# A change to a kernel

A Trainium2 kernel in raw Bass. Each change is traced through the code before it is run; then its result is given, and at the end why.

## The inputs

From the reference program:

~~~python
kernel_name = 'mk_seq_postln_d1_jaxref_r4_957358'
_drawn_inputs = setup_inputs
def setup_inputs(seed: int=0):
    np.random.seed(seed)
    _w = jnp.asarray
    def _L0_attn_setup():
        import jax, jax.numpy as jnp
        import numpy as np
        N_HEAD = 16
        def _rope_cos_sin(T, D):
            half = D // 2
            i = jnp.arange(half, dtype=jnp.float32)
            alpha = 1.0 / 10000.0 ** (2.0 * i / D)
            ang = jnp.arange(T, dtype=jnp.float32)[:, None] * alpha
            return (jnp.cos(ang), jnp.sin(ang))
        def _apply_rope(t, cos, sin):
            half = t.shape[-1] // 2
            xr, xi = (t[..., :half], t[..., half:])
            return jnp.concatenate([xr * cos - xi * sin, xr * sin + xi * cos], axis=-1)
        key = jax.random.key(seed)
        ks = jax.random.split(key, 5)
        B, T, C = (4, 512, 256)
        s = 0.02
        x = jax.random.normal(ks[0], (B, T, C), jnp.float32)
        wq = jax.random.normal(ks[1], (C, C), jnp.float32) * s
        wk = jax.random.normal(ks[2], (C, C), jnp.float32) * s
        wv = jax.random.normal(ks[3], (C, C), jnp.float32) * s
        wp = jax.random.normal(ks[4], (C, C), jnp.float32) * s
        zb = jnp.zeros((C,), jnp.float32)
        return {'x': x, 'wq': wq, 'bq': zb, 'wk': wk, 'bk': zb, 'wv': wv, 'bv': zb, 'wp': wp, 'bp': zb}
    _L0_attn_in = _L0_attn_setup()
    def _L0_ffn_setup():
        import jax, jax.numpy as jnp
        import numpy as np
        TOP_K = 8
        NUM_EXPERTS = 32
        HIDDEN = 256
        EXPERT_DIM = 128
        key = jax.random.key(seed)
        k1, k2, k3, k4 = jax.random.split(key, 4)
        hidden_states = jax.random.normal(k1, (1, 512, HIDDEN), dtype=jnp.float32)
        gate_w = jax.random.normal(k2, (NUM_EXPERTS, HIDDEN), dtype=jnp.float32) * 0.02
        gate_up_w = jax.random.normal(k3, (NUM_EXPERTS, 2 * EXPERT_DIM, HIDDEN), dtype=jnp.float32) * 0.02
        down_w = jax.random.normal(k4, (NUM_EXPERTS, HIDDEN, EXPERT_DIM), dtype=jnp.float32) * 0.02
        return {'hidden_states': hidden_states, 'gate_w': gate_w, 'gate_up_w': gate_up_w, 'down_w': down_w}
    _L0_ffn_in = _L0_ffn_setup()
    _d = {'L0_attn_x': _L0_attn_in['x'], 'L0_attn_wq': _L0_attn_in['wq'], 'L0_attn_bq': _L0_attn_in['bq'], 'L0_attn_wk': _L0_attn_in['wk'], 'L0_attn_bk': _L0_attn_in['bk'], 'L0_attn_wv': _L0_attn_in['wv'], 'L0_attn_bv': _L0_attn_in['bv'], 'L0_attn_wp': _L0_attn_in['wp'], 'L0_attn_bp': _L0_attn_in['bp'], 'L0_ffn_gate_w': _L0_ffn_in['gate_w'], 'L0_ffn_gate_up_w': _L0_ffn_in['gate_up_w'], 'L0_ffn_down_w': _L0_ffn_in['down_w']}
    _x0 = _d['L0_attn_x']
    _d['L0_attn_x'] = jax.random.normal(jax.random.fold_in(jax.random.key(seed), 1), (16, 512, 256), dtype=_x0.dtype)
    del _x0
    return _d
def setup_inputs(seed=0):
    import zlib
    import numpy as np
    out = dict(_drawn_inputs(seed))
    spreads = {'L0_attn_bq': (0.0, 0.8),
     'L0_attn_bk': (0.0, 0.8),
     'L0_attn_bv': (0.0, 0.1),
     'L0_attn_bp': (0.0, 0.1)}
    factors = {'L0_attn_wq': 8.0,
     'L0_attn_wk': 8.0,
     'L0_attn_wv': 4.666,
     'L0_ffn_gate_w': 8.0,
     'L0_ffn_gate_up_w': 8.0,
     'L0_ffn_down_w': 8.0}
    for name, (base, spread) in spreads.items():
        noise = np.random.default_rng([zlib.crc32(name.encode()), seed]).standard_normal(out[name].shape)
        drawn = base * np.exp(spread * noise) if base else spread * noise
        out[name] = jnp.asarray(drawn.astype(out[name].dtype))
    for name, factor in factors.items():
        out[name] = (out[name] * factor).astype(out[name].dtype)
    return out
~~~

## The kernel

This version passes the check below. Parts that the changes do not touch are left out, as marked.

~~~python
from contextlib import ExitStack
import numpy as np
import concourse.bass as bass
import concourse.mybir as mybir
F32 = mybir.dt.float32
BF16 = mybir.dt.bfloat16
F16 = mybir.dt.float16
I32 = mybir.dt.int32
ALU = mybir.AluOpType
ACT = mybir.ActivationFunctionType
AX = mybir.AxisListType
P = 128
B, T, C = 16, 512, 256
H, D = 16, 16
E, F, TOPK = 32, 128, 8
NT = T // P
NC = C // P
NQ = H // 4
# ... lines 19 to 21 left out
KS = 6 * D
KX = KS + 3
DV = D + 1
VW = NT * H * DV + D
MUNITS = [(3, h, 1) for h in range(4)] + [(2, h, 1) for h in range(4)] + [(1, 0, 2), (1, 2, 2), (0, 0, 4)]
# ... lines 27 to 34 stand in the diff
SLOT_REC_IN = 10
SLOT_NUM = 14
# ... lines 37 to 43 stand in the diff
SLOT_RANK = 28
SLOT_WEIGHTS = (29, 30)
SLOT_TABLE = 31
SLOT_TABLE_OUT = 1
# ... lines 48 to 57 stand in the diff
GMAX = max(hi - lo for lo, hi in GROUPS)
RS = [(hi - lo) * T + BLK for lo, hi in GROUPS]
NDUMMY = 32
NROW = [E * rs + NDUMMY * BLK for rs in RS]
MB = GMAX * T // BLK
# ... lines 63 to 71 left out
NACC = 4
NREG = 8
RT = 11
VT = 7
# ... lines 76 to 82 left out
    for (lo, hi), (first, last) in zip(GROUPS, COMBINE):
# ... lines 84 to 88 left out
GROUP_OF = [g for g in range(NG) for _ in range(NSLOT[g])]
def batch_group(b):
    return [g for g, (lo, hi) in enumerate(GROUPS) if lo <= b < hi][0]
def table_of(i):
    return [g for g, (lo, hi) in enumerate(GROUPS) if hi == i]
def y_bank(n):
# ... lines 95 to 100 stand in the diff
    n = NQ * i + e // LE
    if n < E:
        return 0, n
    return (1, n - E) if n - E < 22 else None
def odd_plan():
    bank, at = {}, [0]
    def take(i, *job):
        bank[job] = 6 if i >= B else 4 + at[0] % 3
        at[0] += 1
    for kc in range(NC):
        take(0, "x", 0, kc)
    for n in range(2):
        for half in range(2):
            take(0, "qk", 0, n, half)
# ... lines 115 to 122 stand in the diff
            end, nxt = 1 <= i <= B, i <= B - 2
            for place in range(3):
                if place == 0 and e == SLOT_TABLE_OUT and table_of(i - 1):
                    take(i, "table", i - 1)
                if place == 1:
# ... lines 128 to 135 left out
                    if e in SLOT_PROJECT and end:
                        take(i, "project", i - 1, SLOT_PROJECT.index(e))
                    if e in SLOT_X1 and end:
                        take(i, "x1", i - 1, SLOT_X1.index(e))
                    if e == SLOT_ROUTER and end:
# ... lines 141 to 152 stand in the diff
                    take(i, "gu", p + E * stage - 1)
                    take(i, "dn", p + E * stage - 1)
                if stage == 1 and p in (2, 3):
                    take(i, "fin", p - 2)
    return bank
ODD_BANK = odd_plan()
def odd_bank(*job):
    return ODD_BANK[job]
def build(nc, x, wq, bq, wk, bk, wv, bv, wp, bp, gate_w, gate_up_w, down_w,
          cos_t, sin_t, ident_h, mask_h, route_h, zeros_h, out, NB=B):
    parts_dram = nc.dram_tensor("qk_parts", [B, 2, H * KS, T], BF16, kind="Internal").ap()
    att_dram = nc.dram_tensor("attention", [B, H, 2, D, T], F32, kind="Internal").ap()
    x1_dram = nc.dram_tensor("x1_scratch", [B, T, C], F32, kind="Internal").ap()
    rec_dram = nc.dram_tensor("reciprocals", [B, H, T], F32, kind="Internal").ap()
    xsort = [nc.dram_tensor(f"x_sorted{k}", [NROW[k], 2 * C], F16, kind="Internal").ap() for k in range(NG)]
    ysort = [nc.dram_tensor(f"y_sorted{k}", [NROW[k], C], I32, kind="Internal").ap() for k in range(NG)]
    with ExitStack() as ctx:
        def sb(name, shape, dt=F32):
            return ctx.enter_context(nc.sbuf_tensor(name, shape, dt))
        def sem(name):
            return ctx.enter_context(nc.semaphore(name))
# ... lines 174 to 177 left out
        wkT = sb("wkT", [P, NC, C])
        wvT = sb("wvT", [P, NC, C])
        wpT = sb("wpT", [P, NC, C])
        gateT = sb("gateT", [P, NC, E])
        cosT = sb("cosT", [P, T])
# ... lines 183 to 190 stand in the diff
        maskq = sb("maskq", [P, P], BF16)
        maskk = sb("maskk", [P, P], BF16)
        before = sb("before", [P, P], BF16)
        ones = sb("ones", [P, P], BF16)
        mgh = sb("mgh", [P, E])
        tiny = sb("tiny", [P, 48])
# ... lines 197 to 202 stand in the diff
        jcol, m256 = [route[:, k:k + 1] for k in range(2)], route[:, 2 + NG * E:2 + NG * E + MB]
        base0 = [route[:, 2 + g * E:2 + (g + 1) * E] for g in range(NG)]
        qs = sb("qs", [P, 3, 4, T], BF16)
        ks = sb("ks", [P, 3, 4, T], BF16)
        vx = sb("vx", [P, 2 * VW])
# ... lines 208 to 211 left out
        ynum = sb("ynum", [P, NC, T])
        den = sb("den", [P, H * T // P])
        qf = sb("qf", [P, 2, T])
        pbuf = sb("pbuf", [P, 2, 3, T], BF16)
# ... lines 216 to 219 left out
        mrow = sb("mrow", [12, T], BF16)
        x1 = sb("x1", [P, NT, C])
# ... lines 222 to 225 left out
        mv = sb("mv", [P, NT, 2])
# ... lines 227 to 261 left out
        ps = ctx.enter_context(nc.psum_tensor("ps", [P, 8, 512], F32))
        BANK_G, BANK_U, BANK_ST, BANK_PV, BANK_X = (0, 1), (2, 3), 0, 7, (4, 5)
        s_cst = sem("s_cst")
        s_wnat = sem("s_wnat")
        s_row = [sem("s_row0"), sem("s_row1")]
        s_drow = [sem("s_drow0"), sem("s_drow1")]
        s_set = sem("s_set")
        s_wT = sem("s_wT"); s_wev = sem("s_wev")
        s_sv = sem("s_sv"); s_mid = sem("s_mid")
        s_scl = sem("s_scl"); s_str = sem("s_str"); s_shi = sem("s_shi"); s_slo = sem("s_slo")
        s_mm = sem("s_mm"); s_dtr = sem("s_dtr"); s_dev = sem("s_dev"); s_dm = sem("s_dm")
# ... lines 273 to 279 stand in the diff
        s_mt = sem("s_mt"); s_mr = sem("s_mr")
# ... lines 281 to 288 stand in the diff
        s_tcomp = sem("s_tcomp"); s_ttr = sem("s_ttr"); s_tab = sem("s_tab")
        s_hi = sem("s_hi"); s_lo = sem("s_lo")
        s_xs = [sem(f"s_xs{k}") for k in range(NXR)]
        s_xt = sem("s_xt"); s_xe = sem("s_xe")
        s_g = sem("s_g"); s_u = sem("s_u"); s_d = sem("s_d")
        s_th = sem("s_th"); s_t1 = sem("s_t1"); s_t2 = sem("s_t2"); s_hh = sem("s_hh"); s_h = sem("s_h")
        s_yc = [sem("s_yc0"), sem("s_yc1")]
        s_ys = [sem("s_ys0"), sem("s_ys1")]
        s_yg = [sem(f"s_yg{k}") for k in range(NYG)]
# ... lines 298 to 306 stand in the diff
                eng.wait_ge(s, value)
        def has(i, lo, hi):
            return lo <= i <= hi
# ... lines 310 to 326 left out
        def value_columns(r, t, h):
            at = r * VW + t * H * DV + h * DV
# ... lines 329 to 350 left out
        def _(sp):
            for dst, src in ((ident[:, :], ident_h), (cosT[:, :], cos_t), (sinT[:, :], sin_t)):
                sp.dma_start(dst, src).then_inc(s_cst, 16)
# ... lines 354 to 361 stand in the diff
            for n, src in enumerate((wq, wk)):
                for r in range(2):
                    sp.dma_start(x1T[:, n, r * C:(r + 1) * C],
                                 src.rearrange("(h r j) c -> r h j c", h=H, r=2)[r]).then_inc(s_wnat, 16)
# ... lines 366 to 396 left out
            def reciprocals_in(b):
# ... lines 398 to 401 left out
                for c in range(NC):
                    src = rec_dram[b][8 * c:8 * c + 8, :].rearrange("h (o t) -> h o t", o=1).to_broadcast([8, D, T])
# ... lines 404 to 409 left out
            def write_parts(b, n):
                runs = (((0, 3, 0), (3, 2, 0), (5, 1, 0)), ((0, 3, 0), (3, 2, 1), (5, 1, 2)))[n]
                wait(sp, s_pp, 2 * b + n + 1)
                dst = parts_dram[b, n].rearrange("(p r a) t -> r p a t", r=2, a=6)
                for half in range(2):
                    for at, count, part in runs:
                        src = pbuf[:, half, part:part + count, :] if n == 0 else \
                            pbuf[:, half, part:part + 1, :].to_broadcast([P, count, T])
                        sp.dma_start(dst[half][:, at:at + count, :], src).then_inc(s_qkw, 16)
# ... lines 419 to 429 left out
            def block_in(n):
# ... lines 431 to 439 left out
                src = xsort[g][bass.ds(x_row(n), BLK), :].rearrange("(p m) c -> p m c", m=2)
                sp.dma_start(xnat[:, n % NXR, :, :], src).then_inc(s_xs[n % NXR], 16)
            def block_out(n):
                wait(sp, s_yc[n % 2], n // 2 + 1)
                dst = ysort[GROUP_OF[n // 2]][bass.ds(y_row(n), BLK), :].rearrange("(p m) c -> p m c", m=2)
# ... lines 445 to 477 left out
            for i in range(NB):
                nxt = has(i, 0, NB - 2)
                for e in range(STEPS):
                    m, k = NQ * i + e // LE, e % LE
                    if k == 0 and m + 2 < NQ * NB:
# ... lines 483 to 490 stand in the diff
            for n in range(6):
                block_in(n)
# ... lines 493 to 513 left out
            rows_out(B * NT - 1)
            for r in range(NACC):
                sp.wait_ge(s_os[r], 16 * B * NT // NACC)
        @block.gpsimd
        def _(pool):
# ... lines 519 to 555 stand in the diff
                    wait(pool, s_idx, b + 1)
                    wait(pool, s_lo, b + 1)
                for k in range(TOPK):
                    at = idx[:, b, t * TOPK + k:t * TOPK + k + 1]
                    pool.indirect_dma_start(xsort[g][:, :], bass.IndirectOffsetOnAxis(ap=at, axis=0),
                                            xhl[:, t, :], None).then_inc(s_scat, 16)
            def gather(n):
# ... lines 563 to 570 left out
                at = idx[:, b, t * TOPK + k:t * TOPK + k + 1]
# ... lines 572 to 581 left out
            pool.wait_ge(s_set, N_SET)
            for i in range(NB + 2):
                for e in range(STEPS):
                    if e == 0 and i >= 2:
# ... lines 586 to 602 stand in the diff
            for n in range(B * NT * TOPK):
                gather(n)
                if n % TOPK == 6 and n >= 2 * TOPK - 2:
                    last_rsqrt(n // TOPK - 1)
            last_rsqrt(B * NT - 1)
        @block.tensor
        def _(pe):
            mmul = nc.tensor.matmul
            class Odd:
                last = {}
                def take(self, s, value, *job):
                    k = odd_bank(*job)
                    if k in self.last:
                        wait(pe, *self.last[k])
                    self.last[k] = (s, value)
                    return k
            odd = Odd()
# ... lines 620 to 625 left out
            pe.wait_ge(s_set, N_SET)
            for n, m in enumerate((0, 1)):
                xpose4(n, lambda k: x1T[:, m, (k % 2) * C + (k // 2) * P:(k % 2) * C + (k // 2) * P + P]).then_inc(s_wT, 1)
            for n, nat in enumerate((wv_nat, wp_nat)):
                xpose4(2 + n, lambda k: nat[:, k % 2, (k // 2) * P:(k // 2) * P + P]).then_inc(s_wT, 1)
            for n in range(2):
# ... lines 632 to 637 stand in the diff
                    pe.wait_ge(s_scl, 2 * n + 2)
                    k = odd.take(s_slo, n + 1, "gu", n)
                    xpose4(k, lambda j: rows_gu(n % 2)[:, j % 2, (j // 2) * P:(j // 2) * P + P]).then_inc(s_str, 1)
                    pe.wait_ge(s_drow[n % 2], 16 * (n // 2 + 1))
                    k = odd.take(s_dev, 2 * n + 2, "dn", n)
# ... lines 643 to 645 left out
                if stage == 1 and e in (2, 3):
# ... lines 647 to 652 left out
                    src = (mxd, rwide)[e - 2]
# ... lines 654 to 660 left out
            def p1_qk(b, n, half):
# ... lines 662 to 667 left out
                last.then_inc(s_p1q, 1)
            def p1_v(b, v):
                wait(pe, s_xT, 2 * b + 2)
                k = odd.take(s_vx, 2 * b + v + 1, "v", b, v)
                for m in range(2):
                    t = 2 * v + m
                    for kc in range(NC):
# ... lines 675 to 696 stand in the diff
                last.then_inc(s_mt, 1)
            def score(i, g, k, a):
                m = NQ * i + g
# ... lines 700 to 707 left out
            def pv(i, g, s):
                wait(pe, s_exp, 64 * i + 16 * g + 4 * s + 4)
                if g == 0 and s == 0:
                    wait(pe, s_vx, 2 * (i + 1))
                if s == 0:
                    wait(pe, s_yv, NQ * i + g)
                for j in range(4):
                    last = mmul(ps[32 * j:32 * j + 32, BANK_PV, s * P:T], value_columns(i % 2, s, 4 * g + j),
                                pT[s % 2][:, j, 0:T - s * P],
# ... lines 717 to 729 stand in the diff
                k = odd.take(s_x1T, 2 * b + kc + 1, "x1", b, kc)
                xpose4(k, lambda n: x1[:, n, kc * P:(kc + 1) * P]).then_inc(s_x1t, 1)
# ... lines 732 to 739 left out
            def rank(b):
# ... lines 741 to 743 left out
                for n in range(NT + 1):
                    src = mk[:, NT - n:2 * NT + 1 - n, :].rearrange("p t e -> p (t e)")
# ... lines 746 to 813 left out
            def odd_job(i, e, place):
                end, nxt = has(i, 1, NB), has(i, 0, NB - 2)
# ... lines 816 to 818 left out
                if place == 1:
# ... lines 820 to 827 left out
                    if e in SLOT_PROJECT and end:
                        project(i - 1, SLOT_PROJECT.index(e))
                    if e in SLOT_X1 and end:
                        x1_transpose(i - 1, SLOT_X1.index(e))
                    if e == SLOT_ROUTER and end:
# ... lines 833 to 845 stand in the diff
                for half in range(2):
                    p1_qk(0, n, half)
# ... lines 848 to 855 stand in the diff
                    score(i, g, k, 0)
# ... lines 857 to 885 left out
        def _(act):
            def actv(o, i, f, **k):
                return nc.scalar.activation(o, i, f, **k)
# ... lines 889 to 894 left out
            def scale_rows(stage, e):
                n = e + E * stage - 1
                if 0 <= n < E:
                    act.wait_ge(s_sv, 3 * n + 3)
                    for m in range(2):
                        actv(rows_gu(n % 2)[:, m, :], rows_gu(n % 2)[:, m, :], ACT.Copy,
                             scale=rcp[:, n % 2, m:m + 1]).then_inc(s_scl, 1)
# ... lines 902 to 927 left out
            def x1_out(b, kc):
# ... lines 929 to 932 left out
                wait(act, s_x1t, 2 * b + kc + 1)
                actv(x1T[:, kc, :], ps[:, odd_bank("x1", b, kc), :], ACT.Copy).then_inc(s_x1T, 1)
# ... lines 935 to 946 stand in the diff
                wait(act, s_st, 64 * i + 16 * g + 2 * k + a + 1)
                wait(act, s_pv, 4 * NQ * i + 4 * g + s - 1)
                actv(pT[s % 2][:, h, 0:n], ps[:, BANK_ST + h, 0:n], ACT.Exp,
                     scale=float(1.0 / np.sqrt(np.float32(D)))).then_inc(s_exp, 1)
            def upper_rows(b):
                wait(act, s_x1, NT * (b + 1))
# ... lines 953 to 970 left out
            def tanh(s):
                wait(act, s_g, s + 1)
                wait(act, s_h, s - 1)
                for a in range(2):
                    actv(hf[:, s % 2, a * BLK:(a + 1) * BLK], ps[:, BANK_G[s % 2], a * BLK:(a + 1) * BLK], ACT.Tanh,
                         scale=mgh[:, bass.ds(expert(2 * s + a), 1)]).then_inc(s_th, 1)
            def upper(s):
                wait(act, s_t2, s + 1)
                wait(act, s_d, 2 * (s - 1))
                actv(hh[:, s % 2, :], hf[:, s % 2, :], ACT.Copy).then_inc(s_hh, 1)
            def rows_copy(n):
# ... lines 982 to 984 left out
                wait(act, s_ys[n % 2], 16 * (n // 2))
# ... lines 986 to 992 stand in the diff
                    g, k = e // LE, e % LE
                    if k == 1 and (g > 0 or i > 0):
                        attention_out(*((i, g - 1) if g > 0 else (i - 1, NQ - 1)))
# ... lines 996 to 1001 left out
                    if e in SLOT_X and nxt:
# ... lines 1003 to 1010 stand in the diff
                        router_exp(i - 1)
            attention_out(NB - 1, NQ - 1)
            for n in range(2):
                block_copy(n)
            for k in range(S + LAG):
# ... lines 1016 to 1020 left out
                if k < S:
# ... lines 1022 to 1027 stand in the diff
                    block_copy(2 * k + 3)
                if k >= LAG:
# ... lines 1030 to 1035 left out
        def _(dve):
# ... lines 1037 to 1040 left out
            V.tensor_copy(maskq[:, :], x1[:, 0, 0:P]).then_inc(s_set, 1)
            V.tensor_copy(maskk[:, :], x1[:, 1, 0:P]).then_inc(s_set, 1)
            V.tensor_scalar(before[:, :], x1[:, 0, 0:P], 0.0, None, ALU.is_lt).then_inc(s_set, 1)
            V.memset(ones[:, :], 1.0).then_inc(s_set, 1)
            V.memset(ks[KS:KX, :, :, :], 1.0).then_inc(s_set, 1)
            V.memset(vx[:, :], 1.0).then_inc(s_set, 1)
            V.memset(mhalf[:, :], -0.5).then_inc(s_set, 1)
# ... lines 1048 to 1054 stand in the diff
                    dve.wait_ge(s_row[r], 16 * (e // 2 + 1))
                    V.tensor_reduce(mx2[:, r, :], rows_gu(r), axis=AX.X, op=ALU.max,
# ... lines 1057 to 1065 left out
            def prepare(stage, e):
# ... lines 1067 to 1095 left out
                if stage == 1 and 0 <= n < E // 2:
                    dve.wait_ge(s_dhi, n + 1)
                    V.tensor_tensor(dn[:, 2 * n:2 * n + 2, 1, :], scaled(n % 2), dn[:, 2 * n:2 * n + 2, 0, :],
                                    ALU.subtract).then_inc(s_dlo, 1)
            def rope(b, n, half):
                wait(dve, s_pp, 2 * b + n)
                if n == 0:
                    wait(dve, s_prj, 2 * (b - 2))
                bias = (bqc, bkc)[n]
                wait(dve, s_p1q, 4 * b + 2 * n + half + 1)
# ... lines 1106 to 1131 stand in the diff
                wait(dve, s_spl2, at + 2)
                V.tensor_copy(mp[:, :, 1, :], mr[:, :, :]).then_inc(s_spl2, 1)
                wait(dve, s_spl2, at + 3)
                V.tensor_tensor(mp[:, :, 2, :], mr[:, :, :], mp[:, :, 1, :], ALU.subtract).then_inc(s_spl, 1)
            def router_in(b):
                wait(dve, s_gt, b + 1)
                V.tensor_copy(lg[:, :, :], ps[:, odd_bank("router", b), 0:NT * E].rearrange("p (t e) -> p t e", t=NT)).then_inc(s_rt, 1)
            def router_choice(b, part):
                at = RT * b
# ... lines 1141 to 1148 left out
            def router_mask(b):
                at = RT * b
# ... lines 1151 to 1154 left out
            def rank_in(b):
                wait(dve, s_rank, b + 1)
                wait(dve, s_tcomp, TB[len([1 for lo, hi in GROUPS if hi <= b])])
                at = VT * b
# ... lines 1159 to 1169 left out
            def router_weights(b, part):
# ... lines 1171 to 1181 left out
                else:
# ... lines 1183 to 1185 left out
                    place = pos8[:, :, :].rearrange("p t (k o) -> p t k o", o=1).to_broadcast([P, NT, TOPK, E])
# ... lines 1187 to 1189 left out
            def block_table(g):
# ... lines 1191 to 1204 left out
                for k in range(5):
                    src, dst = cum[k % 2], cum[1 - k % 2]
# ... lines 1207 to 1221 left out
            def table_out(g):
                wait(dve, s_ttr, g + 1)
                V.tensor_copy(tab[:, 2 * SLOT0[g]:2 * SLOT0[g + 1]], ps[0:3, odd_bank("table", GROUPS[g][1]), 0:2 * NSLOT[g]]).then_inc(s_tab, 1)
# ... lines 1225 to 1231 stand in the diff
                tiles = range(2 * v, 2 * v + 2)
                wait(dve, s_ln1, LN * b + 2)
                for t in tiles:
                    V.bn_stats(st[:, t, :], x1[:, t, :]).then_inc(s_ln1, 1)
# ... lines 1236 to 1241 stand in the diff
            def gated(s):
                wait(dve, s_th, 2 * s + 2)
                V.scalar_tensor_tensor(out=hf[:, s % 2, :], in0=hf[:, s % 2, :], scalar=1.0, in1=ps[:, BANK_G[s % 2], :],
                                       op0=ALU.add, op1=ALU.mult).then_inc(s_t1, 1)
# ... lines 1246 to 1279 left out
            def last_stats(q):
                a, at = acc[:, q % NACC, :], 4 * q
# ... lines 1282 to 1300 left out
            def odd_job(i, e, place):
                end, nxt = has(i, 1, NB), has(i, 0, NB - 2)
# ... lines 1303 to 1305 left out
                if place == 1:
                    if e in SLOT_Q and nxt:
# ... lines 1308 to 1351 stand in the diff
                if e == SLOT_DIVIDE:
                    for c in range(NC):
# ... lines 1354 to 1359 stand in the diff
                    lower_rows(i - 1)
                    router_mask(i - 1)
                if e in SLOT_WEIGHTS:
                    router_weights(i - 1, SLOT_WEIGHTS.index(e))
                if e == SLOT_TABLE:
                    for t in table_of(i):
                        block_table(t)
            for i in range(NB):
# ... lines 1368 to 1373 stand in the diff
                        measure(*prep_step(i, e))
                    if e > 0 and prep_step(i, e - 1):
# ... lines 1376 to 1425 left out
~~~

## The check

Each version is built for the chip and then run in the instruction-level simulator with its race detector on. The run must end, and the outputs must be finite and agree with the reference within bounds. A version can fail by a data race, a semaphore race, a deadlock, NaN or inf, wrong values, a read of memory that it has not written, or a refusal by the build. The simulator fills memory that was never written with NaN and refuses most reads of bytes that still belong to an earlier tile. The race detector takes semaphore waits and drains, with what follows from them, as order. Queue order serves between TensorE's matmuls and transposes, except in the row-tile case below; on another engine it does not order a compute instruction's write after an earlier compute instruction's read, whatever the distance. It also counts as data races, when nothing orders them, two engines on one PSUM bank and 32-partition quadrant, reads included; two matmuls from different row tiles of one tiling mode into one bank and quadrant; and two Pool instructions in which different Q7 cores both read or both write the same 16 partitions, the cores being counted from each operand's start partition. A wait on an engine's compute instruction covers its earlier compute instructions. Most reads of SBUF or PSUM bytes last written under another tensor's name are refused, padding included.

## Change 1, to the kernel above

~~~diff
--- before.py
+++ after.py
@@ -27,8 +27,9 @@
 NM = len(MUNITS)
 SLOT_X = (0, 1)
 SLOT_Q = (2, 3)
-SLOT_K = (4, 5)
-SLOT_V = (6, 7)
+SLOT_V = (5, 6)
+SLOT_K = (7, 8)
+SLOT_PARTS = ((3, 4, 5, 6), (8, 9, 10, 12))
 SLOT_DEN = 4
 SLOT_RECIP = 6
 SLOT_REC_OUT = 7
@@ -37,7 +38,7 @@
 SLOT_DIVIDE = 17
 SLOT_PROJECT = (18, 19)
 SLOT_STATS = (19, 20)
-SLOT_NORM = 20
+SLOT_NORM = (20, 21, 22)
 SLOT_X1 = (24, 25)
 SLOT_SPLIT = 26
 SLOT_ROUTER = 26
@@ -48,10 +49,11 @@
 SLOT_TAILS = 3
 STEPS = 32
 LE = STEPS // NQ
-PLACES = [(0, 0), (0, 2), (1, 0), (1, 2), (2, 0), (2, 2), (3, 0), (3, 2), (4, 0), (4, 1), (4, 2)]
+PLACES = [(4, 0), (4, 2), (5, 0), (5, 2), (6, 0), (6, 2), (7, 0), (7, 2), (0, 0), (0, 2), (1, 0)]
 MSLOT = {at: m for m, at in enumerate(PLACES)}
-SPLIT, TURN, ROWS_K = (5, 0), (5, 2), 6
-PREP_K = 6
+MHALF = 4
+SPLIT, TURN, ROWS_K = (1, 2), (2, 2), 3
+PREP_K = 2
 BLK = 256
 GROUPS = ((0, 8), (8, 13), (13, 16))
 NG = len(GROUPS)
@@ -95,6 +97,9 @@
     return (6, 7)[n % 2] if n // 2 >= TWO_Y else 7
 def y_on_vector(n):
     return n % 2 == 1 and n // 2 + LAG < COMBINE[0][0]
+def max_group(i, e):
+    n = NQ * i + e // LE + (2 if e % LE >= MHALF else 1)
+    return n if n < NQ * B else None
 def prep_step(i, e):
     if e % LE != PREP_K:
         return None
@@ -115,8 +120,11 @@
     for v in range(2):
         take(0, "v", 0, v)
     for m in range(NM):
-        take(0, "max", 0, 0, m)
-    take(0, "turn", 0, 0)
+        take(0, "max", 0, m)
+    take(0, "turn", 0)
+    for m, (k, place) in enumerate(PLACES):
+        if k >= MHALF:
+            take(0, "max", 1, m)
     for i in range(B + 2):
         for e in range(STEPS):
             g, k = e // LE, e % LE
@@ -141,12 +149,12 @@
                         take(i, "router", i - 1)
                 if place == 2 and e == SLOT_RANK and end:
                     take(i, "rank", i - 1)
-                if i < B if g < NQ - 1 else nxt:
-                    b, q = (i, g + 1) if g < NQ - 1 else (i + 1, 0)
+                n = max_group(i, e)
+                if n is not None:
                     if (k, place) in MSLOT:
-                        take(i, "max", b, q, MSLOT[k, place])
+                        take(i, "max", n, MSLOT[k, place])
                     if (k, place) == TURN:
-                        take(i, "turn", b, q)
+                        take(i, "turn", n)
             if prep_step(i, e):
                 stage, p = prep_step(i, e)
                 if p + E * stage in range(1, E + 1):
@@ -183,8 +191,8 @@
         sinT = sb("sinT", [P, T])
         bqc = sb("bqc", [P, 2])
         bkc = sb("bkc", [P, 2])
-        bv_b = sb("bv_b", [P, C])
-        bp_b = sb("bp_b", [P, C])
+        bvc = sb("bvc", [P, NC])
+        bias = sb("bias", [P, C])
         ident = sb("ident", [P, P])
         identb = sb("identb", [P, P], BF16)
         identh = sb("identh", [P, P], F16)
@@ -197,6 +205,7 @@
         tcol, st2 = [tiny[:, 0:6], tiny[:, 40:46]], tiny[:, 6:12]
         mv2, ve2, rs2 = tiny[:, 12:16].rearrange("p (r k) -> p r k", r=2), tiny[:, 16:18], tiny[:, 18:20]
         sm, ve, rs, rinv, rc = tiny[:, 20:24], tiny[:, 24:28], tiny[:, 28:32], tiny[:, 32:34], tiny[:, 34:36]
+        nb = tiny[:, 36:40]
         rcb = sb("rcb", [P, C])
         mhalf = sb("mhalf", [P, NT])
         route = sb("route", [P, 2 + NG * E + MB])
@@ -273,7 +282,7 @@
         s_fin = sem("s_fin"); s_rb = sem("s_rb"); s_rcb = sem("s_rcb")
         s_dsc = sem("s_dsc"); s_dhi = sem("s_dhi"); s_dlo = sem("s_dlo")
         s_xin = sem("s_xin"); s_p1t = sem("s_p1t"); s_xT = sem("s_xT")
-        s_p1q = sem("s_p1q"); s_rope = sem("s_rope"); s_pp = sem("s_pp"); s_pp2 = sem("s_pp2"); s_spl2 = sem("s_spl2"); s_qkw = sem("s_qkw")
+        s_p1q = sem("s_p1q"); s_rope = sem("s_rope"); s_pp = sem("s_pp"); s_rot = sem("s_rot"); s_part = sem("s_part"); s_rest = sem("s_rest"); s_spl2 = sem("s_spl2"); s_qkw = sem("s_qkw")
         s_p1v = sem("s_p1v"); s_vx = sem("s_vx")
         s_stk = [sem(f"s_stk{k}") for k in range(3)]
         s_mx = sem("s_mx"); s_red = sem("s_red"); s_spl = sem("s_spl")
@@ -281,8 +290,8 @@
         s_md = [sem(f"s_md{k}") for k in range(3)]
         s_st = sem("s_st"); s_exp = sem("s_exp"); s_pv = sem("s_pv"); s_yv = sem("s_yv")
         s_yw = sem("s_yw"); s_yd = sem("s_yd"); s_dn = sem("s_dn"); s_rw = sem("s_rw")
-        s_xr = sem("s_xr"); s_xb = sem("s_xb"); s_yn = sem("s_yn"); s_yr = sem("s_yr"); s_prj = sem("s_prj")
-        s_ln1 = sem("s_ln1"); s_rs1 = sem("s_rs1"); s_x1 = sem("s_x1"); s_x1s = sem("s_x1s")
+        s_xr = sem("s_xr"); s_yn = sem("s_yn"); s_yr = sem("s_yr"); s_prj = sem("s_prj")
+        s_ln1 = sem("s_ln1"); s_rs1 = sem("s_rs1"); s_nb = sem("s_nb"); s_bmm = sem("s_bmm"); s_bias = sem("s_bias"); s_x1 = sem("s_x1"); s_x1s = sem("s_x1s")
         s_x1t = sem("s_x1t"); s_x1T = sem("s_x1T"); s_gt = sem("s_gt"); s_ve = sem("s_ve")
         s_rt = sem("s_rt"); s_le = sem("s_le"); s_rank = sem("s_rank"); s_val = sem("s_val"); s_idx = sem("s_idx"); s_w8 = sem("s_w8")
         s_scat = sem("s_scat"); s_tail = sem("s_tail")
@@ -298,9 +307,9 @@
         s_x1r = [sem("s_x1r0"), sem("s_x1r1")]
         s_use = sem("s_use"); s_cmb = sem("s_cmb"); s_ve2 = sem("s_ve2"); s_rs2 = sem("s_rs2"); s_nrm = sem("s_nrm")
         s_os = [sem(f"s_os{k}") for k in range(NACC)]
-        N_CST = 16 * (3 + 4 + 2 + 2 + 1)
+        N_CST = 16 * (3 + 4 + 3 + 2 + 1)
         N_WNAT = 16 * (4 + 3)
-        N_SET = 12
+        N_SET = 14
         LN = 10
         def wait(eng, s, value):
             if value > 0:
@@ -354,8 +363,9 @@
             for dst, src in ((bqc, bq), (bkc, bk)):
                 for r in range(2):
                     sp.dma_start(dst[:, r:r + 1], src.rearrange("(h r j o) -> r h j o", h=H, r=2, o=1)[r]).then_inc(s_cst, 16)
-            for dst, src in ((bv_b, bv), (bp_b, bp)):
-                sp.dma_start(dst[:, :], src.rearrange("(o c) -> o c", o=1).to_broadcast([P, C])).then_inc(s_cst, 16)
+            for kc in range(NC):
+                sp.dma_start(bvc[:, kc:kc + 1], bv.rearrange("(n p o) -> n p o", p=P, o=1)[kc]).then_inc(s_cst, 16)
+            sp.dma_start(bias[:, :], bp.rearrange("(o c) -> o c", o=1).to_broadcast([P, C])).then_inc(s_cst, 16)
             sp.dma_start(x1[:, 0, 0:P], mask_h[0]).then_inc(s_cst, 16)
             sp.dma_start(x1[:, 1, 0:P], mask_h[1]).then_inc(s_cst, 16)
             sp.dma_start(route[:, :], route_h).then_inc(s_cst, 16)
@@ -483,8 +493,9 @@
                         load_stack(m + 2)
                     if k == ROWS_K and m + 1 < NQ * NB:
                         max_rows(m + 1)
-                    if e in (9, 13) and nxt:
-                        write_parts(i + 1, (9, 13).index(e))
+                    for n in range(2):
+                        if e == SLOT_PARTS[n][3] and nxt:
+                            write_parts(i + 1, n)
                     if i > 0:
                         end_of_batch(i, e)
                     tails(i, e)
@@ -519,37 +530,14 @@
             def load_x(b):
                 wait(pool, s_p1t, 2 * b)
                 pool.dma_start(xin[:, :, :], x[b].rearrange("(n p) c -> p n c", p=P)).then_inc(s_xin, 16)
-            def split_parts(b, n):
-                wait(pool, s_rope, 8 * b + 4 * n + 4)
-                nc.gpsimd.tensor_tensor(qf[:, 0, :], qf[:, 0, :], ynum[:, 0, :], ALU.subtract).then_inc(s_pp2, 1)
-                nc.gpsimd.tensor_tensor(qf[:, 1, :], qf[:, 1, :], ynum[:, 1, :], ALU.add).then_inc(s_pp2, 1)
-                wait(pool, s_pp2, 10 * b + 5 * n + 2)
-                wait(pool, s_qkw, 192 * b + 96 * n)
-                nc.gpsimd.tensor_scalar(pbuf[:, :, 0, :], qf[:, :, :], 1.0, 0.0, ALU.mult, ALU.add).then_inc(s_pp2, 1)
-                wait(pool, s_pp2, 10 * b + 5 * n + 3)
-                nc.gpsimd.tensor_tensor(qf[:, :, :], qf[:, :, :], pbuf[:, :, 0, :], ALU.subtract).then_inc(s_pp2, 1)
-                wait(pool, s_pp2, 10 * b + 5 * n + 4)
-                nc.gpsimd.tensor_scalar(pbuf[:, :, 1, :], qf[:, :, :], 1.0, 0.0, ALU.mult, ALU.add).then_inc(s_pp2, 1)
-                wait(pool, s_pp2, 10 * b + 5 * n + 5)
-                nc.gpsimd.tensor_tensor(pbuf[:, :, 2, :], qf[:, :, :], pbuf[:, :, 1, :], ALU.subtract).then_inc(s_pp, 1)
             def rsqrt(b):
                 wait(pool, s_ln1, LN * b + LN)
                 nc.gpsimd.tensor_scalar(ve[:, :], mv[:, :, 1], 1.0, EPS, ALU.mult, ALU.add).then_inc(s_ve, 1)
                 wait(pool, s_ve, b + 1)
                 nc.gpsimd.tensor_tensor(rs[:, :], ve[:, :], mhalf[:, :], ALU.pow).then_inc(s_rs1, 1)
-            def ln_norm(b):
-                wait(pool, s_rs1, b + 1)
-                for t in range(NT):
-                    nc.gpsimd.tensor_scalar(x1[:, t, :], x1[:, t, :], mv[:, t, 0:1], rs[:, t:t + 1],
-                                            ALU.subtract, ALU.mult).then_inc(s_x1, 1)
             def store_x1(b):
                 wait(pool, s_x1, NT * (b + 1))
                 pool.dma_start(x1_dram[b].rearrange("(n p) c -> p n c", p=P), x1[:, :, :]).then_inc(s_x1s, 16)
-            def residual(b):
-                wait(pool, s_xr, 16 * (b + 1))
-                nc.gpsimd.tensor_tensor(x1[:, :, :], x1[:, :, :],
-                                        bp_b[:, :].rearrange("p (o c) -> p o c", o=1).to_broadcast([P, NT, C]),
-                                        ALU.add).then_inc(s_xb, 1)
             def scatter(b, t):
                 g = batch_group(b)
                 if t == 0:
@@ -586,17 +574,11 @@
                         scatter(i - 2, 1)
                     if e == 2 and i + 2 < NB:
                         load_x(i + 2)
-                    if e == 4 and has(i, 0, NB - 2):
-                        split_parts(i + 1, 0)
-                    if e == 6 and has(i, 0, NB - 2):
-                        split_parts(i + 1, 1)
-                    if e == 13 and has(i, 1, NB):
-                        residual(i - 1)
-                    if e in (14, 17) and i >= 2:
-                        scatter(i - 2, (14, 17).index(e) + 2)
-                    if e == SLOT_NORM and has(i, 1, NB):
+                    if e in (5, 10) and i >= 2:
+                        scatter(i - 2, (5, 10).index(e) + 2)
+                    if e == SLOT_NORM[0] and has(i, 1, NB):
                         rsqrt(i - 1)
-                        ln_norm(i - 1)
+                    if e == SLOT_NORM[2] and has(i, 1, NB):
                         store_x1(i - 1)
                     if e == 29 and has(i, 1, NB):
                         scatter(i - 1, 0)
@@ -632,6 +614,9 @@
                 last = nc.tensor.transpose(ps[:, 4, n * E:(n + 1) * E], gate_nat[:, n * P:(n + 1) * P], ident[0:E, 0:E])
             last.then_inc(s_wT, 1)
             pe.wait_ge(s_wev, 5)
+            for kc in range(NC):
+                last = mmul(ps[:, BANK_PV, 0:C], x1[:, 2 + kc, 0:P], wpT[:, kc, :], start=(kc == 0), stop=(kc == NC - 1))
+            last.then_inc(s_bmm, 1)
             def prepare(stage, e):
                 n = e + E * stage - 1
                 if 0 <= n < E:
@@ -675,22 +660,21 @@
                         last = mmul(ps[:, k, m * C:(m + 1) * C], xTden[:, kc, t * P:(t + 1) * P], wvT[:, kc, :],
                                     start=(kc == 0), stop=(kc == NC - 1))
                 last.then_inc(s_p1v, 1)
-            def max_unit(b, g, m):
+            def max_unit(at, m):
                 tt, h0, nh = MUNITS[m]
-                at = NQ * b + g
                 r, n = at % 3, (tt + 1) * P
                 if m == 0:
                     wait(pe, s_stk[r], 32 * (at // 3 + 1))
-                k = odd.take(s_red, NM * NQ * b + NM * g + m + 1, "max", b, g, m)
+                k = odd.take(s_red, NM * at + m + 1, "max", at, m)
                 for a in range(nh):
                     h = h0 + a
                     mmul(ps[:, k, a * n:(a + 1) * n], qs[0:KS, r, h, tt * P:(tt + 1) * P], ks[0:KS, r, h, 0:n],
                          start=True, stop=False)
                     last = mmul(ps[:, k, a * n + tt * P:(a + 1) * n], identb[:, :], maskq[:, :], start=False, stop=True)
                 last.then_inc(s_mx, 1)
-            def max_transpose(b, g):
-                wait(pe, s_spl, 4 * b + g + 1)
-                k = odd.take(s_mr, 4 * b + g + 1, "turn", b, g)
+            def max_transpose(at):
+                wait(pe, s_spl, at + 1)
+                k = odd.take(s_mr, at + 1, "turn", at)
                 o = ps[:, k, :].bitcast(BF16)
                 for t in range(NT):
                     last = nc.tensor.transpose(o[0:12, t * P:(t + 1) * P], mp[:, t, :, :].rearrange("q a h -> q (a h)"), identb[:, :])
@@ -717,13 +701,15 @@
                                 start=(s == 0), stop=(s == NT - 1), tile_position=(0, 32 * j))
                 last.then_inc(s_pv, 1)
             def project(b, v):
+                wait(pe, s_bias, 1)
                 wait(pe, s_yn, 2 * b + 2)
                 k = odd.take(s_ln1, LN * b + v + 1, "project", b, v)
                 for m in range(2):
                     t = 2 * v + m
+                    mmul(ps[:, k, m * C:(m + 1) * C], ident[:, :], bias[:, :], start=True, stop=False)
                     for kc in range(NC):
                         last = mmul(ps[:, k, m * C:(m + 1) * C], ynum[:, kc, t * P:(t + 1) * P], wpT[:, kc, :],
-                                    start=(kc == 0), stop=(kc == NC - 1))
+                                    start=False, stop=(kc == NC - 1))
                 last.then_inc(s_prj, 1)
             def x1_transpose(b, kc):
                 wait(pe, s_x1, NT * (b + 1))
@@ -833,13 +819,12 @@
                         router(i - 1)
                 if place == 2 and e == SLOT_RANK and end:
                     rank(i - 1)
-                g, k = e // LE, e % LE
-                if has(i, 0, NB - 1) if g < NQ - 1 else nxt:
-                    b, q = (i, g + 1) if g < NQ - 1 else (i + 1, 0)
+                k, n = e % LE, max_group(i, e)
+                if n is not None:
                     if (k, place) in MSLOT:
-                        max_unit(b, q, MSLOT[k, place])
+                        max_unit(n, MSLOT[k, place])
                     if (k, place) == TURN:
-                        max_transpose(b, q)
+                        max_transpose(n)
             for kc in range(NC):
                 p1_transpose(0, kc)
             for n in range(2):
@@ -848,8 +833,11 @@
             for v in range(2):
                 p1_v(0, v)
             for m in range(NM):
-                max_unit(0, 0, m)
-            max_transpose(0, 0)
+                max_unit(0, m)
+            max_transpose(0)
+            for m, (k, place) in enumerate(PLACES):
+                if k >= MHALF:
+                    max_unit(1, m)
             for i in range(NB):
                 for e in range(STEPS):
                     g, k = e // LE, e % LE
@@ -935,12 +923,31 @@
             def router_exp(b):
                 wait(act, s_rt, RT * b + RT)
                 actv(le[:, :, :], lg[:, :, :], ACT.Exp).then_inc(s_le, 1)
-            def max_out(b, g):
-                wait(act, s_mt, 4 * b + g + 1)
-                m = NQ * b + g - 1
+            def max_out(at):
+                wait(act, s_mt, at + 1)
+                m = at - 1
                 if m >= 0:
                     wait(act, s_md[m % 3], 16 * (m // 3 + 1))
-                actv(mrow[:, :], ps[0:12, odd_bank("turn", b, g), :].bitcast(BF16)[:, 0:T], ACT.Copy).then_inc(s_mr, 1)
+                actv(mrow[:, :], ps[0:12, odd_bank("turn", at), :].bitcast(BF16)[:, 0:T], ACT.Copy).then_inc(s_mr, 1)
+            def part_copy(b, n, part):
+                at = 2 * b + n
+                if part == 0:
+                    wait(act, s_rot, 2 * at + 2)
+                    wait(act, s_qkw, 96 * at)
+                else:
+                    wait(act, s_rest, at + 1)
+                actv(pbuf[:, :, part, :], qf[:, :, :], ACT.Copy).then_inc(s_part, 1)
+            def values(b, v):
+                wait(act, s_pv, 4 * NQ * (b - 1))
+                wait(act, s_p1v, 2 * b + v + 1)
+                at = (b % 2) * VW + 2 * v * H * DV
+                dst = vx[:, at:at + 2 * H * DV].rearrange("p (m h d) -> p m h d", m=2, h=H)
+                actv(dst[:, :, :, 0:D], ps[:, odd_bank("v", b, v), :].rearrange("p (m h d) -> p m h d", m=2, h=H),
+                     ACT.Copy).then_inc(s_vx, 1)
+            def ln_norm(b):
+                wait(act, s_nb, b + 1)
+                for t in range(NT):
+                    actv(x1[:, t, :], x1[:, t, :], ACT.Identity, bias=nb[:, t:t + 1], scale=rs[:, t:t + 1]).then_inc(s_x1, 1)
             def exp(i, g, k, a):
                 s, h = k // 2, 2 * (k % 2) + a
                 n = T - s * P
@@ -986,7 +993,13 @@
                 actv(ysb[:, n % 2, :, :].rearrange("p m c -> p (m c)"), ps[:, y_bank(n), :], ACT.Copy).then_inc(s_yc[n % 2], 1)
             for kc in range(NC):
                 x_out(0, kc)
-            max_out(0, 0)
+            part_copy(0, 0, 0)
+            part_copy(0, 0, 1)
+            part_copy(0, 1, 0)
+            part_copy(0, 1, 1)
+            for v in range(2):
+                values(0, v)
+            max_out(0)
             for i in range(NB):
                 nxt, end = has(i, 0, NB - 2), has(i, 1, NB)
                 for e in range(STEPS):
@@ -1003,8 +1016,15 @@
                         x_out(i + 1, SLOT_X.index(e))
                     if e in SLOT_X1 and end:
                         x1_out(i - 1, SLOT_X1.index(e))
-                    if k == TURN[0] and (g < NQ - 1 or nxt):
-                        max_out(*((i, g + 1) if g < NQ - 1 else (i + 1, 0)))
+                    if e in SLOT_V and nxt:
+                        values(i + 1, SLOT_V.index(e))
+                    for n in range(2):
+                        if e in SLOT_PARTS[n][1:3] and nxt:
+                            part_copy(i + 1, n, SLOT_PARTS[n][1:3].index(e))
+                    if k == TURN[0] and max_group(i, e) is not None:
+                        max_out(max_group(i, e))
+                    if e == SLOT_NORM[2] and end:
+                        ln_norm(i - 1)
                     if e == SLOT_SPLIT and end:
                         upper_rows(i - 1)
                     if e == SLOT_RANK and end:
@@ -1022,6 +1042,8 @@
                     tanh(k)
                 if k >= LAG:
                     rows_copy(2 * (k - LAG))
+                if e == SLOT_NORM[2] and i == NB:
+                    ln_norm(i - 1)
                 if e in SLOT_X1 and i == NB:
                     x1_out(i - 1, SLOT_X1.index(e))
                 if k < S:
@@ -1048,7 +1070,11 @@
             V.memset(mk[:, 0:NT, :], 0.0).then_inc(s_set, 1)
             V.memset(mk[:, 2 * NT, :], 0.0).then_inc(s_set, 1)
             V.tensor_copy(base[:, :], base0[0]).then_inc(s_set, 1)
+            for kc in range(NC):
+                V.tensor_copy(x1[:, 2 + kc, 0:P], bvc[:, kc:kc + 1].to_broadcast([P, P])).then_inc(s_set, 1)
             dve.wait_ge(s_set, N_SET)
+            dve.wait_ge(s_bmm, 1)
+            V.tensor_tensor(bias[:, :], bias[:, :], ps[:, BANK_PV, 0:C], ALU.add).then_inc(s_bias, 1)
             def measure(stage, e):
                 if stage == 0:
                     r = e % 2
@@ -1106,26 +1132,31 @@
                 for dst, tab_ in ((qf[:, half, :], cosT), (ynum[:, 1 - half, :], sinT)):
                     V.scalar_tensor_tensor(out=dst, in0=ps[:, odd_bank("qk", b, n, half), :], scalar=bias[:, half:half + 1], in1=tab_[:, :],
                                            op0=ALU.add, op1=ALU.mult).then_inc(s_rope, 1)
-            def values(b, v):
-                wait(dve, s_pv, 4 * NQ * (b - 1))
-                wait(dve, s_p1v, 2 * b + v + 1)
-                at = (b % 2) * VW + 2 * v * H * DV
-                dst = vx[:, at:at + 2 * H * DV].rearrange("p (m h d) -> p m h d", m=2, h=H)
-                V.tensor_tensor(dst[:, :, :, 0:D],
-                                ps[:, odd_bank("v", b, v), :].rearrange("p (m h d) -> p m h d", m=2, h=H),
-                                bv_b[:, :].rearrange("p (o h d) -> p o h d", o=1, h=H).to_broadcast([P, 2, H, D]),
-                                ALU.add).then_inc(s_vx, 1)
-            def reduce_unit(b, g, m):
+            def rotate(b, n):
+                wait(dve, s_rope, 8 * b + 4 * n + 4)
+                V.tensor_tensor(qf[:, 0, :], qf[:, 0, :], ynum[:, 0, :], ALU.subtract).then_inc(s_rot, 1)
+                V.tensor_tensor(qf[:, 1, :], qf[:, 1, :], ynum[:, 1, :], ALU.add).then_inc(s_rot, 1)
+            def rest(b, n):
+                at = 2 * b + n
+                wait(dve, s_rot, 2 * at + 2)
+                wait(dve, s_part, 2 * at + 1)
+                V.tensor_tensor(qf[:, :, :], qf[:, :, :], pbuf[:, :, 0, :], ALU.subtract).then_inc(s_rest, 1)
+            def last_part(b, n):
+                at = 2 * b + n
+                wait(dve, s_rest, at + 1)
+                wait(dve, s_part, 2 * at + 2)
+                V.tensor_tensor(pbuf[:, :, 2, :], qf[:, :, :], pbuf[:, :, 1, :], ALU.subtract).then_inc(s_pp, 1)
+            def reduce_unit(at, m):
                 tt, h0, nh = MUNITS[m]
                 n = (tt + 1) * P
-                wait(dve, s_mx, NM * NQ * b + NM * g + m + 1)
+                wait(dve, s_mx, NM * at + m + 1)
                 V.tensor_reduce(mn[:, tt, h0:h0 + nh],
-                                ps[:, odd_bank("max", b, g, m), 0:nh * n].rearrange("p (a n) -> p a n", a=nh),
+                                ps[:, odd_bank("max", at, m), 0:nh * n].rearrange("p (a n) -> p a n", a=nh),
                                 axis=AX.X, op=ALU.max, negate=True).then_inc(s_red, 1)
-            def split_max(b, g):
-                wait(dve, s_red, NM * NQ * b + NM * g + NM)
-                wait(dve, s_mt, 4 * b + g)
-                at = 12 * b + 3 * g
+            def split_max(m):
+                wait(dve, s_red, NM * m + NM)
+                wait(dve, s_mt, m)
+                at = 3 * m
                 V.tensor_copy(mp[:, :, 0, :], mn[:, :, :]).then_inc(s_spl2, 1)
                 wait(dve, s_spl2, at + 1)
                 V.tensor_tensor(mr[:, :, :], mn[:, :, :], mp[:, :, 0, :], ALU.subtract).then_inc(s_spl2, 1)
@@ -1225,7 +1256,7 @@
             def ln_add(b, v):
                 wait(dve, s_prj, 2 * b + v + 1)
                 if v == 0:
-                    wait(dve, s_xb, b + 1)
+                    wait(dve, s_xr, 16 * (b + 1))
                 part = x1[:, 2 * v:2 * v + 2, :].rearrange("p n c -> p (n c)")
                 V.tensor_tensor(part, part, ps[:, odd_bank("project", b, v), :], ALU.add).then_inc(s_ln1, 1)
             def ln_stats(b, v):
@@ -1236,6 +1267,11 @@
                 wait(dve, s_ln1, LN * b + 4 * v + 4)
                 for t in tiles:
                     V.bn_aggr(mv[:, t, :], st[:, t, :]).then_inc(s_ln1, 1)
+            def mean_column(b):
+                wait(dve, s_rs1, b + 1)
+                wait(dve, s_x1, NT * b)
+                V.scalar_tensor_tensor(out=nb[:, :], in0=mv[:, :, 0], scalar=-1.0, in1=rs[:, :],
+                                       op0=ALU.mult, op1=ALU.mult).then_inc(s_nb, 1)
             def lower_rows(b):
                 wait(dve, s_hi, b + 1)
                 V.tensor_tensor(xhl[:, :, C:2 * C], x1[:, :, :], xhl[:, :, 0:C], ALU.subtract).then_inc(s_lo, 1)
@@ -1308,44 +1344,30 @@
                         rope(i + 1, 0, SLOT_Q.index(e))
                     if e in SLOT_K and nxt:
                         rope(i + 1, 1, SLOT_K.index(e))
-                    if e in SLOT_V and nxt:
-                        values(i + 1, SLOT_V.index(e))
                     if e in SLOT_PROJECT and end:
                         ln_add(i - 1, SLOT_PROJECT.index(e))
                     if e == SLOT_ROUTER and end:
                         router_in(i - 1)
                 if place == 2 and e == SLOT_RANK and end:
                     rank_in(i - 1)
-                g, k = e // LE, e % LE
-                if has(i, 0, NB - 1) if g < NQ - 1 else has(i, 0, NB - 2):
-                    b, q = (i, g + 1) if g < NQ - 1 else (i + 1, 0)
+                k, n = e % LE, max_group(i, e)
+                if n is not None:
                     if (k, place) in MSLOT:
-                        reduce_unit(b, q, MSLOT[k, place])
+                        reduce_unit(n, MSLOT[k, place])
                     if (k, place) == SPLIT:
-                        split_max(b, q)
-            def split_first(n):
-                dve.wait_ge(s_rope, 4 * n + 4)
-                V.tensor_tensor(qf[:, 0, :], qf[:, 0, :], ynum[:, 0, :], ALU.subtract).then_inc(s_pp2, 1)
-                V.tensor_tensor(qf[:, 1, :], qf[:, 1, :], ynum[:, 1, :], ALU.add).then_inc(s_pp2, 1)
-                if n == 1:
-                    dve.wait_ge(s_qkw, 96)
-                for part in range(2):
-                    dve.wait_ge(s_pp2, 5 * n + 2 + 2 * part)
-                    V.tensor_copy(pbuf[:, :, part, :], qf[:, :, :]).then_inc(s_pp2, 1)
-                    dve.wait_ge(s_pp2, 5 * n + 3 + 2 * part)
-                    if part == 0:
-                        V.tensor_tensor(qf[:, :, :], qf[:, :, :], pbuf[:, :, 0, :], ALU.subtract).then_inc(s_pp2, 1)
-                    else:
-                        V.tensor_tensor(pbuf[:, :, 2, :], qf[:, :, :], pbuf[:, :, 1, :], ALU.subtract).then_inc(s_pp, 1)
+                        split_max(n)
             for n in range(2):
                 for half in range(2):
                     rope(0, n, half)
-                split_first(n)
-            for v in range(2):
-                values(0, v)
+                rotate(0, n)
+                rest(0, n)
+                last_part(0, n)
             for m in range(NM):
-                reduce_unit(0, 0, m)
-            split_max(0, 0)
+                reduce_unit(0, m)
+            split_max(0)
+            for m, (k, place) in enumerate(PLACES):
+                if k >= MHALF:
+                    reduce_unit(1, m)
             def end_of_batch(i, e):
                 if e == SLOT_RECIP:
                     reciprocals(i - 1)
@@ -1354,6 +1376,8 @@
                         divide(i - 1, c)
                 if e in SLOT_STATS:
                     ln_stats(i - 1, SLOT_STATS.index(e))
+                if e == SLOT_NORM[1]:
+                    mean_column(i - 1)
                 if e in (SLOT_ROUTER, SLOT_ROUTER + 1):
                     router_choice(i - 1, e - SLOT_ROUTER)
                 if e == SLOT_ROUTER + 1:
@@ -1368,6 +1392,14 @@
                 for e in range(STEPS):
                     for place in range(3):
                         odd_job(i, e, place)
+                    for n in range(2):
+                        if i < NB - 1:
+                            if e == SLOT_PARTS[n][0]:
+                                rotate(i + 1, n)
+                            if e == SLOT_PARTS[n][1]:
+                                rest(i + 1, n)
+                            if e == SLOT_PARTS[n][2]:
+                                last_part(i + 1, n)
                     if i > 0:
                         end_of_batch(i, e)
                     if prep_step(i, e):
~~~

### Trace

1. Hunks in order.
 - Constants: V moves to e=5,6 and K to 7,8. SLOT_PARTS, SLOT_NORM=(20,21,22), PLACES, MHALF=4, SPLIT=(1,2), TURN=(2,2), ROWS_K=3 and PREP_K=2 are set.
 - `max_group`, odd_plan: maxima are numbered by group and start one group earlier (banks 4-6).
 - SBUF: `bv_b`, `bp_b` become `bvc`, `bias`; `nb` is tiny[:,36:40].
 - Semaphores: s_pp2 and s_xb go; s_rot, s_part, s_rest, s_nb, s_bmm, s_bias come. N_CST counts 13, N_SET 14.
 - SP: bias loads, write_parts at e=6,12.
 - Pool: split_parts, ln_norm and residual go; scatters at 5,10.
 - PE: a bias product into bank 7, bias rows in `project`, max jobs.
 - ACT: part_copy, values, ln_norm.
 - DVE: bias add, rotate/rest/last_part, mean_column; values go.

2. Setup counts. s_cst: 3+4+2 (`bvc`)+1 (`bias`)+2+1 = 13, matching N_CST. Two added `V.tensor_copy(x1[:, 2 + kc, 0:P], ...)` raise N_SET 12→14. The masks sit in x1 rows 0 and 1, so rows 2 and 3 do not collide. `tiny` columns: rc ends at 36, nb is 36:40, the second `tcol` starts at 40. SBUF use falls by about 1 KiB.

3. Bias algebra. Stationary x1[:,2+kc,0:P] holds bv[k] in every column, so bank 7 gets the sum over k of bv[k]·wpT[k,c] in each row; adding bp gives `bias`. Softmax weights sum to one after division, so bv may leave the values and enter here. PE waits s_set and s_wev 5 before reading; DVE waits s_bmm 1 before reading bank 7.

4. May the first `pv` write bank 7 while DVE reads it? `pv` waits s_vx 2. ACT `values(0,*)` follows part_copy(0,1,1), which waited s_rest 2, issued on DVE after the bias add. That wait covers the add, so the bank is ordered. Whether the s_wev evacuations sit on ACT or DVE is in left-out lines; nothing printed between the DVE setup and `measure` is an evacuation.

5. `project`: for each m a start=True matmul of ident×bias, then two accumulating ones. The Trainium skill's PSUM page says a first matmul clears the bits, not the data, of the whole bank. The m=0 group is complete when m=1 clears, so its 256 columns survive. `wait(pe, s_bias, 1)` orders `bias`.

6. Q/K parts, at=2b+n. rotate adds 2 to s_rot, and part_copy 0 waits 2at+2: 2, 4, ..., 64 for at=31. `rest` overwrites qf after s_part 2at+1; part_copy 1 reads it after s_rest at+1; last_part waits s_part 2at+2. The next rope waits s_pp 2b+n, hence both ACT reads of qf are finished. rotate reads ynum, and the same s_pp covers it before rope rewrites ynum.

7. pbuf reuse. Part 0 waits s_qkw 96·at; each write_parts makes 2×3 DMAs of 16 = 96. Parts 1 and 2 inherit that wait through ACT and s_part. For b=0, n=1 it needs 96 from write_parts(0,0), which needs s_pp 1, reached by last_part(0,0) before. No cycle.

8. Loop waits: rotate e=3, ACT part 0 e=4, rest e=4, ACT part 1 e=5, last_part e=5, SP e=6; then 8, 9, 9, 10, 10, 12. DVE in e=4 waits for ACT in e=4, which needs PE scores of e=4. PE's max jobs at (4,0) and (4,2) need banks freed by reduces that DVE issues before `rest`. K ropes at 7,8 need s_pp from e=5. This moves forward.

9. Max pipeline. Prologue: group 0 all 11, turn 0, group 1 m=0..7. At i=0,e=0: k=0 gives n=1, m=8,9; k=1 m=10, then split at (1,2), turn at (2,2), max_out at k=2, max_rows(1) at k=3. From k=4, n=2. Its stack is issued at k=0 by load_stack(m+2), and max_unit waits s_stk. Middle, unit 4i+2: load_stack(4i+4) at e=16 follows write_parts at e=12. End: unit 62 at k≥4 gives n=64, None; unit 62 at k<4 gives 63; unit 63 none. s_red thresholds NM·at+m+1 rise in issue order in plan and code alike.

10. mn is rewritten by reduce_unit(1,0) after split_max(0) reads it. Both are DVE, and queue order would not order this. `wait(dve, s_spl2, at + 2)` inside split_max waits on the last op that reads mn, so the later reduce is ordered. mp is guarded by s_mt ≥ m.

11. `values` on ACT: s_pv 16(b-1) frees the buffer of batch b-2; the preceding exp at k=5 already waited at least 16i+1. The memset of vx is ordered through s_rest. The odd bank is released by s_vx, still 2b+v+1. The strided write goes to SBUF, legal for ScalarE.

12. LayerNorm. ln_add inherits the x1 load through s_xr 16(b+1). Pool rs → s_rs1 → mean_column → s_nb → ACT ln_norm, so ACT sees rs, nb and x1. nb reuse waits s_x1 NT·b. mv: the next bn_aggr follows mean_column's read on DVE; lower_rows waits s_hi, raised by ACT after s_x1 and so after s_nb. rs: Pool's store_x1 waits s_x1 before the next rsqrt. Formula: rs·x − mean·rs. In the tail, `e == SLOT_NORM[2] and i == NB` runs ln_norm(15) ahead of x1_out.

13. Moving K behind V: p1_v reads xTden, and the tensor's name hints that reciprocals_in (e=10) may land there. Old V at 7 was the last reader; now K at 8 may be. The waits of reciprocals_in are left out, so whether they name K's semaphore is not visible. This remains an open risk, not a finding.

14. Pool scatters at 5,10: they follow t=0 (s_idx, s_lo) and t=1 in queue, so the data is already awaited.

15. Forecast: the printed chains close, counts agree, and no cycle appears. The riskiest printed new access is ACT's read of qf beside DVE's in-place rest, closed by `wait(dve, s_part, 2 * at + 1)`. The remaining doubt is the unseen wait of reciprocals_in, which would be a data race. The version is expected to pass.

Verdict before the run: it passes the check (chance of passing: 69 in 100).

### Result

The version passed the check. It also gave the right result on a Trainium2 chip.

## Why change 1 passed

A near version deadlocked:

~~~text
DeadlockException: Deadlock detected!
simulate(): machine quiescent with 15 timeline(s) still parked — deadlock:
  Core 0: PE waits for DVE, DVE waits for PE.
  Core 0: PE is stuck at I-12027 (Matmult, kernel.py:671): s_slo (Sem114) is 0 and must be >= 1. DVE I-55947 (TensorTensor, kernel.py:1096) would add 1, but comes 1 instruction after I-55945, where DVE is stuck; 31 more instructions would add to it.
  Core 0: DVE is stuck at I-55945 (TensorReduce, kernel.py:1153): s_mx (Sem141) is 40 and must be >= 41. PE I-12028 (Matmult, kernel.py:673) would add 1, but comes 1 instruction after I
~~~

From that version to this one:

~~~diff
--- before.py
+++ after.py
@@ -54,5 +54,5 @@
 MHALF = 4
 SPLIT, TURN, ROWS_K = (1, 2), (2, 2), 3
-PREP_K = 6
+PREP_K = 2
 BLK = 256
 GROUPS = ((0, 8), (8, 13), (13, 16))
~~~

The weakest place is the three-bank odd rotation, `4 + at[0] % 3`. In each prep step where `p + E * stage` is 1 to 32, the plan takes banks for "gu" and "dn" at the end of the step. On DVE, `measure` and the branch `if e > 0 and prep_step(i, e - 1):` follow that step's odd jobs, so the release `s_slo` comes only at the end of the next step.

With PREP_K=6, e=14 gives gu 0 and dn 0 two banks. At e=15 max (7,0), m=6, takes the third, and (7,2), m=7, takes gu 0's. PE waits `s_slo` ≥ 1. DVE's reduce of that unit waits `s_mx` = 11·3+7+1 = 41 and precedes the TensorTensor that would raise `s_slo`. The message shows exactly this: `s_mx` at 40, `s_slo` at 0.

`PREP_K = 2` keeps it right: PLACES has no place with k=3. There e=3 or e=19 brings at most one printed odd job, which takes the third bank, and DVE raises `s_slo` at the end of that step, before k=4; the line that raises `s_dev` is left out. The kernel before the change used k=6 safely because its places ended at k=4.

The rule comes from the code: a bank's release that DVE makes must precede, on DVE, any reduce whose unit needs that bank. The body of that DVE branch is left out; that it is `prepare` is likely, and the message gives the order.

The trace in hindsight. No step decided it: PREP_K appears only in step 1, and step 15's no-cycle claim was reached without following the gu and dn banks. Step 8 is false in "need banks freed by reduces": at e=4 the (4,0) and (4,2) units wait on `s_rope` and `s_mr` for i=0 and i=9 to 14, and on gu's `s_slo` and dn's `s_dev` for i=1 to 8. It missed the one dependency that deadlocks the near version. Step 13 rested on left-out waits of `reciprocals_in`, and step 4 partly on left-out evacuations; the pass settles both for the checker on this program. The counts in steps 2, 6, 7 and 9 hold.

To carry over. When jobs move within a rotation of a few PSUM banks, list the takes in order and check that each bank's releasing instruction precedes, on its engine, any wait for the job that takes the bank next.
